# A change to a kernel

A Trainium2 kernel in Tile. Each change is traced through the code before it is run; then its result is given, and at the end why.

## The inputs

From the reference program:

~~~python
kernel_name = 'mk_conv_seq_d2_conv_nchw1024_0b55bf'
~~~

The reference program's inputs, by name, type and shape:

~~~text
x: float32 [4, 1024, 56, 56]
L0_conv_w1: float32 [256, 1024, 1, 1]
L0_conv_b1: float32 [256]
L0_conv_w_off: float32 [18, 256, 3, 3]
L0_conv_b_off: float32 [18]
L0_conv_w2: float32 [256, 256, 3, 3]
L0_conv_b2: float32 [256]
L0_conv_w3: float32 [1024, 256, 1, 1]
L0_conv_b3: float32 [1024]
L1_conv_w1: float32 [256, 1024, 1, 1]
L1_conv_b1: float32 [256]
L1_conv_g1: float32 [256]
L1_conv_be1: float32 [256]
L1_conv_w2: float32 [256, 256, 3, 3]
L1_conv_b2: float32 [256]
L1_conv_g2: float32 [256]
L1_conv_be2: float32 [256]
L1_conv_w3: float32 [1024, 256, 1, 1]
L1_conv_b3: float32 [1024]
L1_conv_g3: float32 [1024]
L1_conv_be3: float32 [1024]
L1_conv_residual_scale: float32 [1]
~~~

## The kernel

This version passes the check below. Parts that the changes do not touch are left out, as marked.

~~~python
from contextlib import ExitStack
import concourse.bass as bass
import concourse.tile as tile
from concourse import mybir
from concourse.masks import make_identity
from concourse._compat import with_exitstack
F32 = mybir.dt.float32
I32 = mybir.dt.int32
AF = mybir.ActivationFunctionType
ALU = mybir.AluOpType
N, CIN, H, W = 4, 1024, 56, 56
CB = 256
KC = CIN // 128
KB = CB // 128
HW = H * W
ROWS = 8
BLK = ROWS * W
NJ = H // ROWS
NB = N * NJ
PW = W + 2
TAPS = 9
OFFS = 2 * TAPS
QUADS = H // 4 // 2
HALF = 4 * QUADS
PIECE = QUADS * W
SEQ = (1, 2, 3, 4, 0, 5)
TARGET = (0, 0, 1, 2, 3, 3)
WIN = (2, 4, 5)
EARLY = (2, 4)
SIZES = (512, 512, 512, 512, 384, 384, 320)
STARTS = [sum(SIZES[:j]) for j in range(NJ)]
NTILES = (HW + 127) // 128
NT = 4
R2S = 5
# ... lines 35 to 44 left out
for _n, _k in (("a_b1", KB), ("a_b2", KB), ("a_b3", KC),
               ("b1", KB), ("g1", KB), ("be1", KB),
# ... lines 47 to 52 left out
def deform_bottleneck_then_bn_bottleneck(
# ... lines 54 to 64 left out
    chan: bass.AP,
    res_scale: bass.AP,
    out: bass.AP,
):
    nc = tc.nc
    const = ctx.enter_context(tc.tile_pool(name="const", bufs=1))
    dram = ctx.enter_context(tc.tile_pool(name="dram", bufs=1, space=bass.MemoryType.DRAM))
    x_v = x.rearrange("n (k p) h w -> n p k (h w)", p=128)
    out_v = out.rearrange("n (k p) h w -> n p k (h w)", p=128)
    x1_d = dram.tile([N, CIN, HW], F32, tag="x1_d", name="x1_d")
    x1_v = x1_d.rearrange("n (k p) q -> n p k q", p=128)
    u0_d = dram.tile([128, KB * 3 * CB], F32, tag="u0_d", name="u0_d")
    y1_d = dram.tile([N, CB, HW], F32, tag="y1_d", name="y1_d")
    y1_v = y1_d.rearrange("n (k p) q -> n p k q", p=128)
    tables = [
        dram.tile([TROWS, 2, CB], F32, tag=f"table{n}", name=f"table{n}") for n in range(N)
    ]
# ... lines 82 to 88 stand in the diff
    def cols(name, k):
        c = COLS[name]
# ... lines 91 to 98 stand in the diff
            nc.vector.bn_aggr(mv[:, i, :], stats[:, i])
        return scale_shift_of(mv[:, :, 0], mv[:, :, 1], k, g, be, name)
    def scale_shift_of(mean, var, k, g, be, name, bias=None):
        sc = const.tile([128, k], F32, tag=f"sc_{name}", name=f"sc_{name}")
        sh = const.tile([128, k], F32, tag=f"sh_{name}", name=f"sh_{name}")
        nc.scalar.activation(sc, var, AF.Sqrt, bias=eps_t)
        nc.vector.reciprocal(sc, sc)
        nc.vector.tensor_mul(sc, sc, g)
        if bias is None:
            nc.vector.tensor_mul(sh, mean, sc)
            nc.vector.tensor_sub(sh, be, sh)
        else:
            nc.vector.tensor_add(sh, mean, bias)
            nc.vector.tensor_sub(sh, bias, sh)
            nc.vector.tensor_mul(sh, sh, sc)
# ... lines 114 to 120 stand in the diff
    m_t = const.tile([128, 1], F32, tag="m_t", name="m_t")
    sp = const.tile([128, 1], F32, tag="sp", name="sp")
    nc.vector.tensor_scalar_mul(e_t, s_t, -1.0)
    nc.vector.tensor_tensor(e_t, e_t, s_t, ALU.min)
    nc.scalar.activation(e_t, e_t, AF.Exp)
    nc.vector.tensor_scalar_add(u_t, e_t, 1.0)
# ... lines 127 to 135 left out
    nc.vector.tensor_scalar_max(sp, s_t, 0.0)
# ... lines 137 to 139 left out
    us = {}
    with ExitStack() as l0:
        wp = l0.enter_context(tc.tile_pool(name="w_l0", bufs=1))
        l0a = ExitStack()
        wa = l0a.enter_context(tc.tile_pool(name="w_l0a", bufs=1, side="right"))
        xin = l0a.enter_context(tc.tile_pool(name="xin", bufs=4, side="right"))
        worka = l0a.enter_context(tc.tile_pool(name="work_a", bufs=1, side="right"))
        xres = l0.enter_context(tc.tile_pool(name="xres", bufs=5))
        gat = l0.enter_context(tc.tile_pool(name="gat", bufs=8))
        work = l0.enter_context(tc.tile_pool(name="work", bufs=2))
        w3p = l0.enter_context(tc.tile_pool(name="work3", bufs=3))
        positions = l0.enter_context(tc.tile_pool(name="positions", bufs=1))
# ... lines 152 to 157 stand in the diff
        boff = wp.tile([128, 2 * TAPS], F32, tag="boff", name="boff")
        w2 = wp.tile([128, 7, TAPS, 128], F32, tag="w2", name="w2")
        w3 = wp.tile([128, KB, CIN], F32, tag="w3", name="w3")
        c1w = wp.tile([128, KC, CB], F32, tag="c1w", name="c1w")
        def load_later():
            w2_v = a_w2.rearrange("(h p) t (o m) -> o h p t m", p=128, m=128)
# ... lines 164 to 172 left out
        pos = wp.tile([128, NTILES, TAPS, 2], F32, tag="pos", name="pos")
        pix_i = wp.tile([128, NTILES], I32, tag="pix_i", name="pix_i")
        nc.gpsimd.iota(pix_i, pattern=[[128, NTILES]], base=0, channel_multiplier=1)
        pix = wp.tile([128, NTILES], F32, tag="pix", name="pix")
        nc.vector.tensor_copy(pix, pix_i)
        row = wp.tile([128, NTILES, 2], F32, tag="row", name="row")
        late = wp.tile([128, NTILES], F32, tag="late", name="late")
        nc.vector.tensor_scalar(late, pix, 0.5, 1.0 / W, op0=ALU.add, op1=ALU.mult)
# ... lines 181 to 184 left out
        nc.vector.scalar_tensor_tensor(
            row[:, :, 1], row[:, :, 0], -float(W), pix, ALU.mult, ALU.add
        )
        for k in range(TAPS):
            for d, step in ((0, k // 3 - 1), (1, k % 3 - 1)):
                nc.vector.tensor_scalar(
                    pos[:, :, k, d], row[:, :, d], float(step), None, op0=ALU.add
                )
        def load_zeros():
            zero = w3p.tile([128, CB], F32, tag="s", name="zero", bufs=8)
            nc.vector.memset(zero[: PW + 2], 0.0)
            for n in range(N):
# ... lines 197 to 206 left out
        xts = {}
        def load_x(n, j, kk):
            if n == N:
                return
            if (n, j) == (0, 0):
                nc.sync.dma_start(w1[:, kk : kk + 2], w1_v[:, kk : kk + 2])
# ... lines 213 to 218 stand in the diff
            xts[n, j, kk] = xt
        zero_col = wp.tile([128, 1], F32, tag="zero_col", name="zero_col")
        nc.vector.memset(zero_col, 0.0)
        def begin_with(z, bias):
            nc.scalar.activation(
                z, zero_col.to_broadcast([128, z.shape[1]]), AF.Identity, bias=bias
            )
        BEGUN, LAST = "begun", "last"
        def run(jobs):
            next(jobs[0])
            yield BEGUN
            next(jobs[1])
            for i, job in enumerate(jobs):
                if i == len(jobs) - 1:
                    yield LAST
                yield from job
                if i + 2 < len(jobs):
                    next(jobs[i + 2])
        for i in range(2):
            z = psz.tile([128, 512], F32, tag="z", name=f"z_{i}")
            for c in range(4):
                nc.tensor.matmul(
                    z[:, c * 128 : (c + 1) * 128], ident, ident, start=(c == 0), stop=True,
                    skip_group_check=True,
                )
        def stage_a(n, j):
            b = n * NJ + j
            f = feat
            def clip(h, acc, bias):
                nc.scalar.activation(
                    f[:, h, :, 1 : 1 + W],
                    acc.rearrange("p (r w) -> p r w", w=W),
# ... lines 251 to 262 left out
            following = (n, j + 1) if j + 1 < NJ else (n + 1, 0)
            if n == 0:
                sums = [
                    pst.tile([128, 512], F32, tag=f"tap{2 * (j % 2) + h}", name=f"acc1_{b}_{h}")[
                        :, :BLK
                    ]
                    for h in range(KB)
                ]
# ... lines 271 to 278 stand in the diff
            else:
                def channels(h):
                    z = psz.tile([128, 512], F32, tag="z", name=f"acc1_{b}_{h}")[:, :BLK]
                    begin_with(z, col("a_b1", h))
                    yield
# ... lines 284 to 290 stand in the diff
                yield from run([channels(h) for h in range(KB)])
            if j > 1:
                yield from stage_b(n, j - 2)
            yield None
            ft = worka.tile([128, QFULL + 1, CB], F32, tag="ft", name=f"ft_{b}")
            for half in range(2):
                tp = ps1.tile([128, 2, CB], F32, tag="bank", name=f"ftp_{b}_{half}")
                for i in range(2):
                    t = 2 * half + i
                    m = 128 if t < QFULL else QREST
                    for h in range(KB):
                        fv = f[:, h].rearrange("p r w -> p (r w)")
                        nc.tensor.transpose(
                            tp[:m, i, h * 128 : (h + 1) * 128],
                            fv[:, t * 128 : t * 128 + m],
                            ident,
                        )
                yield CB
                if half == 0:
                    nc.scalar.copy(ft[:, 0:2, :], tp)
                else:
                    nc.scalar.copy(ft[:, 2, :], tp[:, 0, :])
                    nc.scalar.copy(ft[:QREST, 3, :], tp[:QREST, 1, :])
            q = PW * (ROWS * j + 1)
            for corner, s in enumerate((0, PW)):
                r = q - s + TPAD
                nc.sync.dma_start(
                    tables[n][r : r + QFULL * 128, corner, :].rearrange("(t p) c -> p t c", p=128),
                    ft[:, :QFULL, :],
                )
# ... lines 321 to 326 stand in the diff
                    nc.tensor.matmul(
                        pm[64 * h : 64 * h + 64, :],
                        woff[:, h, kj, :],
                        f[:, h, :, kj : kj + W],
                        start=(kj == 0),
                        stop=(kj == 2),
                    )
            yield 3 * BLK
            part = worka.tile([128, BLK], F32, tag="part", name=f"part_{b}")
            nc.scalar.copy(part, pm)
            for ki in range(3):
                y0, y1 = ROWS * j + 1 - ki, ROWS * (j + 1) + 1 - ki
                lo, hi = max(y0, 0), min(y1, H)
                for h in range(KB):
                    to = (3 * h + ki) * OFFS
                    at = 64 * h + ki * OFFS
                    nc.sync.dma_start(
                        offc[to : to + OFFS, lo * W : hi * W],
                        part[at : at + OFFS, (lo - y0) * W : (hi - y0) * W],
                    )
        def stage_b(n, j):
            t0 = STARTS[j] // 128
            nt = (SIZES[j] + 127) // 128
            wts[n, j] = positions.tile([128, 4, nt, TAPS], F32, tag=f"wts{j}", name=f"wts_{n}_{j}")
            idxs[n, j] = positions.tile([128, nt, TAPS], I32, tag=f"idxs{j}", name=f"idxs_{n}_{j}")
# ... lines 352 to 354 left out
            for t in range(nt):
                nc.tensor.transpose(
                    po[:, t],
                    offc[:, (t0 + t) * 128 : (t0 + t + 1) * 128],
                    ident[:rows, :rows],
                )
            yield nt * 128
            shape = [128, NT, TAPS, 2]
            o = work.tile(shape, F32, tag="o", name=f"o_{n}_{j}", bufs=1)[:, :nt]
            oi = work.tile(shape, I32, tag="oi", name=f"oi_{n}_{j}", bufs=1)[:, :nt]
            fl = work.tile(shape, F32, tag="fl", name=f"fl_{n}_{j}", bufs=1)[:, :nt]
            hi = work.tile(shape, F32, tag="hi", name=f"hi_{n}_{j}", bufs=1)[:, :nt]
            lo = work.tile(shape, F32, tag="lo", name=f"lo_{n}_{j}", bufs=1)[:, :nt]
            off = worka.tile([128, BLK], F32, tag="part", name=f"off_{n}_{j}")
# ... lines 369 to 377 left out
            nc.vector.tensor_scalar(o, o, -1.0, float(H), op0=ALU.max, op1=ALU.min)
            nc.vector.tensor_copy(oi, o)
            nc.vector.tensor_scalar(fl, oi, float(H - 1), None, op0=ALU.min)
# ... lines 381 to 387 left out
            nc.vector.scalar_tensor_tensor(
                o[:, :, :, 0], fl[:, :, :, 0], float(PW), fl[:, :, :, 1], ALU.mult, ALU.add
            )
            nc.vector.tensor_scalar(
                idxs[n, j], o[:, :, :, 0], float(PW + 1 + TPAD), None, op0=ALU.add
            )
        taps = [(n, j, k) for n in range(N) for j in range(NJ) for k in range(TAPS)]
        samples, turned, accs, r2s = {}, {}, {}, {}
        def sample(n, j, k):
            size = SIZES[j]
            for t in range((size + 127) // 128):
                m = min(128, size - t * 128)
                g = gat.tile([128, 4 * CB], F32, tag="g", name=f"g_{n}_{j}_{k}_{t}")
# ... lines 401 to 408 left out
                s = w3p.tile([128, CB], F32, tag="s", name=f"s_{n}_{j}_{k}_{t}", bufs=8)
                wt = wts[n, j][:m, :, t, k : k + 1]
                nc.scalar.activation(s[:m], g[:m, 0:CB], AF.Copy, scale=wt[:, 0])
                for corner in range(1, 4):
                    nc.vector.scalar_tensor_tensor(
                        s[:m],
                        g[:m, corner * CB : (corner + 1) * CB],
# ... lines 416 to 421 left out
        def turn(n, j, k):
            size = SIZES[j]
            half = size // 2
            sts = w3p.tile([128, 7, 256], F32, tag="sts", name=f"sts_{n}_{j}_{k}", bufs=2)
# ... lines 426 to 429 left out
            for t in range((size + 127) // 128):
                m = min(128, size - t * 128)
                s = samples.pop((n, j, k, t))
                for h in range(KB):
                    nc.tensor.transpose(
                        banks[h][:, t * 128 : t * 128 + m],
                        s[:m, h * 128 : (h + 1) * 128],
                        ident[:m, :m],
                    )
            for h, to in ((0, sts[:, 0:3:2, :half]), (1, sts[:, 3:5, :half])):
                nc.scalar.copy(to, banks[h][:, :size].rearrange("p (e q) -> p e q", e=2))
# ... lines 441 to 446 left out
        def tap(n, j, k):
            size = SIZES[j]
            half = size // 2
# ... lines 450 to 456 left out
            for i, (a, b) in enumerate(PRODUCTS):
                nc.tensor.matmul(
# ... lines 459 to 462 left out
                    stop=(k == TAPS - 1),
                    skip_group_check=True,
                )
            if k == TAPS - 1:
                r2 = work.tile([128, KB, 512], F32, tag="r2", name=f"r2_{n}_{j}", bufs=R2S)
                p3, p5, p4 = (
                    w3p.tile([128, CB], F32, tag="p", name=f"p{i}_{n}_{j}", bufs=3)[:, :half]
                    for i in (3, 5, 4)
                )
                r = [[r2[:, o, e * half : (e + 1) * half] for e in range(2)] for o in range(KB)]
                nc.scalar.copy(r2[:, 0, :size], accs[n, j][0][:, :size])
                nc.scalar.copy(p3, sums[2])
                nc.scalar.copy(p5, sums[3])
                nc.scalar.copy(r2[:, 1, :size], accs[n, j][2][:, :size])
# ... lines 477 to 485 left out
                for o in range(KB):
                    nc.scalar.activation(
                        r2[:, o, :size], r2[:, o, :size], AF.Relu, bias=col("a_b2", o)
                    )
                r2s[n, j] = r2
        def stage_c(n, j):
            b = n * NJ + j
            size = SIZES[j]
            blk = slice(STARTS[j], STARTS[j] + size)
            r2 = r2s.pop((n, j))
            xrs, x1ts, y1s = {}, {}, []
            def load(k):
                if k < KC:
                    xrs[k] = xres.tile([128, 512], F32, tag="xr", name=f"xr_{b}_{k}")[:, :size]
                    nc.sync.dma_start(xrs[k], x_v[n, :, k, blk])
            def wide(k):
                z = psz.tile([128, 512], F32, tag="z", name=f"pr_{b}_{k}")[:, :size]
                nc.scalar.copy(z, xrs[k])
                load(k + 5)
                yield
                for h in range(KB):
                    nc.tensor.matmul(
                        z,
                        w3[:, h, k * 128 : (k + 1) * 128],
                        r2[:, h, :size],
# ... lines 511 to 513 left out
                    )
                yield KB * size
                x1t = w3p.tile([128, 512], F32, tag="x1t", name=f"x1t_{b}_{k}", bufs=X1S)
                x1ts[k] = x1t = x1t[:, :size]
                nc.scalar.activation(x1t, z, AF.Relu, bias=col("a_b3", k))
                nc.sync.dma_start(x1_v[n, :, k, blk], x1t)
# ... lines 520 to 528 stand in the diff
                yield
                for i in range(KC // 2):
                    k = part * KC // 2 + i
                    nc.tensor.matmul(
                        z,
                        c1w[:, k, h * 128 : (h + 1) * 128],
                        x1ts[k],
                        start=False,
                        stop=(i == KC // 2 - 1),
                        skip_group_check=True,
# ... lines 539 to 547 stand in the diff
                + [first(h, 0) for h in range(KB)]
                + [wide(k) for k in range(KC // 2 + 1, KC)]
                + [first(h, 1) for h in range(KB)]
            )
# ... lines 552 to 557 stand in the diff
        def filters():
            pool = l1.enter_context(tc.tile_pool(name="filters", bufs=1, side="right"))
            many = KB * (HALF + 2) * W
            ends = pool.tile([128, many], F32, tag="rows", name="ends")
            each = KB * 3 * CB
            w_0, w_2 = ends[:, :each], ends[:, each : 2 * each]
            for p in range(1, 5):
                u[p] = pool.tile([128, KB, 3, CB], F32, tag=f"u{p}", name=f"u{p}")
# ... lines 566 to 569 left out
            yield
            stt = nc.vector.scalar_tensor_tensor
            nc.vector.tensor_add(u1, w_0, w_2)
            yield
            nc.vector.tensor_sub(u2, u3, u1)
            yield
            nc.vector.tensor_add(u1, u3, u1)
            yield
            nc.vector.tensor_scalar_mul(u2, u2, 1.0 / 6)
            nc.vector.tensor_scalar_mul(u1, u1, -1.0 / 6)
            yield
            stt(u4, w_2, 4.0, w_0, ALU.mult, ALU.add)
            yield
            stt(u3, u3, 2.0, u4, ALU.mult, ALU.add)
            yield
            stt(u4, u4, 2.0, u3, ALU.mult, ALU.subtract)
            yield
            nc.vector.tensor_scalar_mul(u3, u3, 1.0 / 24)
            nc.vector.tensor_scalar_mul(u4, u4, 1.0 / 24)
            yield
            nc.vector.tensor_scalar_mul(w_0, w_0, 0.25)
            nc.sync.dma_start(u0_d, w_0)
            yield
            flat = pool.tile([128, many], F32, tag="rows", name="rows")
            first_rows.append(flat.rearrange("p (h r w) -> p h r w", h=KB, w=W))
            raw_rows(first_rows[0][:, :, : HALF + 1], 0, 0)
            yield
# ... lines 597 to 602 stand in the diff
            yield
            nc.vector.tensor_add(w_1, w_1, us[p])
            nc.vector.tensor_scalar_mul(w_1, w_1, 0.5)
            yield
            nc.vector.tensor_sub(us[p], us[p], w_1)
            yield
        def raw_rows(to, n, half):
            lo = HALF * half
            for h in range(KB):
                nc.sync.dma_start(
                    to[:, h].rearrange("p r w -> p (r w)"),
                    y1_v[n, :, h, lo * W : (lo + HALF + 1 - half) * W],
                )
        for kk in range(0, KC, 2):
            load_x(0, 0, kk)
        woff_in = worka.tile([128, QFULL + 1, CB], F32, tag="ft", name="woff_in")
# ... lines 619 to 628 left out
        for kk in range(0, KC, 2):
            load_x(0, 1, kk)
        nc.sync.dma_start(boff, a_boff.to_broadcast([128, 2 * TAPS]))
        nc.vector.tensor_tensor(
            pos.rearrange("p t k d -> p t (k d)"),
            pos.rearrange("p t k d -> p t (k d)"),
            boff.rearrange("p (o c) -> p o c", o=1).to_broadcast([128, NTILES, 2 * TAPS]),
            ALU.add,
        )
        for j in range(NJ):
# ... lines 639 to 644 left out
        first_ones = [(n, j) for n in range(1, N) for j in range(NJ)]
        last_ones = []
        share = (
            len(first_ones) * (KB * KC * BLK + 3 * BLK + 2 * CB + NT * 128)
            + (N * HW - SIZES[-1]) * 2 * KB * KC
        ) / (N * HW * TAPS)
        running = []
        def due(n, j, k):
            if n + 1 == N or (j, k) != (NJ - 1, TAPS - 3):
                return False
            return (first_ones and first_ones[0][0] == n + 1) or {stage, upcoming} & set(running)
        def next_stage(n, j, passed):
            if first_ones and first_ones[0][0] == n + 1 and first_ones[0][1] <= j + 1:
                if first_ones[0][1] <= passed * (NJ + 1) or not last_ones:
                    running.append(stage_a(*first_ones.pop(0)))
                    return running[-1]
            if last_ones:
                return stage_c(*last_ones.pop(0))
            return None
        for _ in last_positions(0):
            pass
        ahead = iter(taps)
# ... lines 667 to 673 stand in the diff
            nxt = next(ahead, None)
# ... lines 675 to 688 stand in the diff
            while budget > 0 or due(n, j, k):
                if stage is None:
                    stage = waiting or upcoming
                    if stage is None:
                        stage = next_stage(n, j, passed)
                        if stage is None:
                            break
                    elif stage is upcoming:
                        upcoming = None
                cost = next(stage, 0)
                if cost == LAST:
                    upcoming = next_stage(n, j, passed)
                    if upcoming is not None:
                        next(upcoming)
                elif cost == 0:
                    if stage is waiting:
                        waiting = None
                    stage = None
                elif cost in (None, BEGUN):
                    if not due(n, j, k):
# ... lines 709 to 714 stand in the diff
            for at in stage:
                if at == LAST and last_ones:
# ... lines 717 to 723 stand in the diff
        psq = l1.enter_context(tc.tile_pool(name="psq", bufs=4, space=bass.MemoryType.PSUM))
        psb = l1.enter_context(tc.tile_pool(name="psb", bufs=4, space=bass.MemoryType.PSUM))
        wino = l1.enter_context(tc.tile_pool(name="wino", bufs=1))
        stt = nc.vector.scalar_tensor_tensor
        v, vs = [], []
        for p in range(6):
# ... lines 730 to 732 left out
            v.append(t)
            width = W if p in WIN else PW // 2
            vs.append(wino.tile([128, QUADS, KB, width], F32, tag=f"vs{p}", name=f"vs{p}"))
        u[0] = wino.tile([128, KB, 3, CB], F32, tag="u0", name="u0")
        nc.sync.dma_start(u[0], u0_d.rearrange("p (h j o) -> p h j o", h=KB, j=3))
        u[5] = wino.tile([128, KB, 3, CB], F32, tag="u5", name="u5")
        nc.sync.dma_start(u[5], b_w2.rearrange("(h p) (i j) o -> i p h j o", p=128, j=3)[2])
        for p in range(6):
            if p not in us:
                us[p] = wino.tile([128, KB, CB], F32, tag=f"us{p}", name=f"us{p}")
        sum_t = wino.tile([128, KB, QUADS, W], F32, tag="sum_t", name="sum_t")
        far_t = wino.tile([128, KB, QUADS, W], F32, tag="far_t", name="far_t")
        parts = [(n, half) for n in range(N) for half in range(2)]
        def by_rows(flat):
            return flat.rearrange("p (r h w) -> p r h w", h=KB, w=W)
        rows_t = first_rows[0]
        size = (HALF + 2) * KB * W
        first_d = by_rows(y2[N - 2].rearrange("p h q -> p (h q)")[:, :size])
        next_d = by_rows(rows_t.rearrange("p h r w -> p (h r w)"))
        edge = wino.tile([128, KB, W], F32, tag="edge", name="edge")
        def load(i):
            n, half = parts[i]
            d = next_d if i else first_d
            pieces = []
            if i == 0:
                for h in range(KB):
                    pieces.append((d[:, 1:, h, :], rows_t[:, h, : HALF + 1, :], h))
            else:
                lo = HALF * half
                land = y2[N - 1].rearrange("p h (r w) -> p h r w", w=W)[
                    :, :, lo : lo + HALF + 1 - half
                ]
                if half:
                    nc.sync.dma_start(edge, y1_v[n, :, :, (lo - 1) * W : lo * W])
                raw_rows(land, n, half)
                for h in range(KB):
                    if half:
                        pieces.append((d[:, 0, h, :], edge[:, h], h))
                    pieces.append((d[:, 1 : 1 + HALF + 1 - half, h, :], land[:, h], h))
            nc.gpsimd.memset(d[:, HALF + 1 if half else 0], 0.0)
            for to, of, h in pieces:
                for e in range(2):
                    c = slice(e * (W // 2), (e + 1) * (W // 2))
                    nc.scalar.activation(
                        to[..., c],
                        of[..., 1 - e : W : 2],
                        AF.Relu,
                        bias=sh1[:, h : h + 1],
                        scale=sc1[:, h : h + 1],
                    )
            return d
        def inputs(i, d, ps):
            half_c = PW // 2
            for p in ps:
                if p in WIN and i:
                    nc.gpsimd.memset(v[p][:, :, :, 0:1], 0.0)
            for hs in [slice(h, h + 1) for h in range(KB)] if i == 0 else [slice(0, KB)]:
                def row(r):
                    return d[:, r : r + 4 * (QUADS - 1) + 1 : 4, hs, :]
                def of(p):
                    return v[p][:, :, hs, 1 : 1 + W]
                if len(ps) == 2:
                    p, q = ps
                    x = of(q)
# ... lines 797 to 803 left out
                    stt(of(p), y, float(p + 1) / 2, x, ALU.mult, ALU.add)
                    stt(of(q), y, -float(p + 1) / 2, x, ALU.mult, ALU.add)
                else:
                    (p,) = ps
                    r = 0 if p == 0 else 1
                    stt(of(p), row(r + 2), -5.0, row(r + 4), ALU.mult, ALU.add)
                    stt(of(p), row(r), 4.0, of(p), ALU.mult, ALU.add)
                for p in ps:
                    if p in WIN:
                        x0, x1 = v[p][:, :, hs, 1:half_c], v[p][:, :, hs, half_c : 2 * half_c - 1]
                        nc.vector.tensor_add(vs[p][:, :, hs, : W // 2], x1, x0)
                        nc.vector.tensor_sub(vs[p][:, :, hs, W // 2 :], x0, x1)
                        x = v[p][:, :, hs].rearrange("p r h (e c) -> p r h e c", e=2)
                        to, nxt = x[..., : half_c - 1], x[..., 1:]
                        nc.vector.tensor_sub(to, nxt, to)
# ... lines 819 to 823 left out
        half_w = W // 2
        def rows_of(n, half, r):
            t = y2[n].rearrange("p o (r w) -> p o r w", w=W)
            r0 = HALF * half + r
            return t[:, :, r0 : r0 + 4 * (QUADS - 1) + 1 : 4, :]
        def halves(i, p):
            n, half = parts[i]
            to = rows_of(n, half, TARGET[p])
            return to[:, :, :, 0:W:2], to[:, :, :, 1:W:2]
# ... lines 833 to 835 left out
        def products(ps, terms, first=False, last=False, alone=False):
            for o in range(KB):
                of = slice(o * 128, (o + 1) * 128)
                pairs = [(wt[:, h, of], x[:, :, h]) for h in range(KB) for wt, x in terms]
                for j, (wt, x) in enumerate(pairs):
                    nc.tensor.matmul(
# ... lines 842 to 844 left out
                        start=first and j == 0 and (alone or o == 0),
# ... lines 846 to 848 left out
        def begin(i, p):
            even, odd = halves(i, p)
            q = bank(psq, "q", i, p, half_w)
            if p in WIN:
                products(q, [(us[p], vs[p][..., half_w:])], first=True)
                nc.scalar.activation(odd, q, AF.Copy, scale=-2.0)
                return q
            x0, x1 = v[p][..., : PW // 2], v[p][..., PW // 2 :]
            products(
                q,
                [(u[p][:, :, c], x1[..., c // 2 : c // 2 + half_w]) for c in (0, 2)],
                first=True,
            )
            b = bank(psb, "b", i, p, half_w + 1)
            products(b, [(u[p][:, :, 1], x0)], first=True, last=True, alone=True)
            for o in [slice(o, o + 1) for o in range(KB)] if p == 1 else [slice(0, KB)]:
                bias = col("b2", o.start) if p == 1 else 0.0
                nc.scalar.activation(odd[:, o], q[:, o], AF.Identity, bias=bias)
                nc.scalar.activation(
                    even[:, o], b[:, o, :, :half_w], AF.Identity, bias=bias, scale=-1.0
                )
            nc.vector.tensor_add(odd, odd, b[..., 1:])
            return q
        def middle(i, p, q):
            if p in WIN:
                even, _ = halves(i, p)
                products(q, [(u[p][:, :, 1], vs[p][..., :half_w])])
                nc.scalar.copy(even, q)
# ... lines 877 to 882 stand in the diff
                b = bank(psb, "b", i, p, half_w)
                products(b, [(u[p][:, :, 0], x0)], first=True, last=True, alone=True)
                nc.vector.tensor_add(odd, odd, q)
                nc.vector.tensor_sub(even, even, b)
            else:
                products(
                    q,
                    [(us[p], vs[p][..., :half_w]), (u[p][:, :, 2], vs[p][..., 1 : 1 + half_w])],
                    last=True,
# ... lines 892 to 902 stand in the diff
            elif p == 4:
                nc.vector.tensor_add(far_t, r[2], r[3])
                nc.vector.tensor_sub(r[3], r[2], r[3])
                for o in range(KB):
                    stt(r[2][:, o], far_t[:, o], 4.0, sum_t[:, o], ALU.mult, ALU.add)
                nc.vector.tensor_add(sum_t, sum_t, far_t)
# ... lines 909 to 919 stand in the diff
        ENDS = (0, len(parts) - 1)
        between = len(parts) - 2
        CUTS = 2
        moved = wino.tile([128, 2, KB, between * CUTS], F32, tag="moved", name="moved")
        mv_0 = wino.tile([128, KB, 2], F32, tag="mv_0", name="mv_0")
        away = wino.tile([128, KB], F32, tag="away", name="away")
        passed = wino.tile([128, HALF * W // CUTS], F32, tag="passed", name="passed")
        in_sum = wino.tile([128, 2, KB], F32, tag="in_sum", name="in_sum")
        def reference():
            for o in range(KB):
                nc.vector.bn_aggr(mv_0[:, o, :], y2_stats[:, o, 3 : 3 + 4 * 6])
            nc.vector.tensor_scalar_mul(away, mv_0[:, :, 0], -1.0)
        def passes(i):
            n, half = parts[i]
            size = HALF * W // CUTS
            for o in range(KB):
                for c in range(CUTS):
                    at = half * HALF * W + c * size
                    k = (i - 1) * CUTS + c
                    for f, func in enumerate((AF.Identity, AF.Square)):
                        nc.scalar.activation(
                            passed,
                            y2[n][:, o, at : at + size],
# ... lines 943 to 946 left out
                        yield
        def gather():
            count = float(between * HALF * W)
            whole = y2_stats[:, :, 0:3]
            nc.vector.tensor_reduce(in_sum, moved, mybir.AxisListType.X, ALU.add)
            nc.vector.memset(whole[:, :, 0], count)
            stt(whole[:, :, 1], in_sum[:, 0], 1.0 / count, mv_0[:, :, 0], ALU.mult, ALU.add)
            nc.vector.tensor_mul(in_sum[:, 0], in_sum[:, 0], in_sum[:, 0])
            stt(
                whole[:, :, 2], in_sum[:, 0], -1.0 / count, in_sum[:, 1], ALU.mult, ALU.add
            )
        ds = {0: load(0)}
# ... lines 959 to 967 stand in the diff
        for i, p in [(i, p) for i in range(len(parts)) for p in SEQ] + [(len(parts), None)]:
            begun = begin(i, p) if p is not None else None
            if before is not None:
                j, q, _ = before
                end(*before)
                if j + 1 < len(parts) and q in (2, 4, 0, 5):
                    inputs(j + 1, ds[j + 1], (q - 1, q) if q in (2, 4) else (q,))
                if q == SEQ[-1]:
                    if j == 0:
                        reference()
                    elif j not in ENDS:
# ... lines 979 to 981 left out
                if (j, q) == (len(parts) - 1, SEQ[-2]):
                    gather()
            if p is not None:
                middle(i, p, begun)
            if p == SEQ[0] and i + 1 < len(parts):
                ds[i + 1] = load(i + 1)
            before = (i, p, begun)
    sc2, sh2 = scale_shift(y2_stats, KB, cols("g2", KB), cols("be2", KB), "bn2")
    l3 = ExitStack()
    ps2 = l3.enter_context(tc.tile_pool(name="ps2_l1", bufs=1, space=bass.MemoryType.PSUM))
    ps1 = l3.enter_context(tc.tile_pool(name="ps1_l1", bufs=6, space=bass.MemoryType.PSUM))
    fin = ctx.enter_context(tc.tile_pool(name="fin", bufs=FIN))
    c3w = fin.tile([128, KB, CIN], F32, tag="c3w", name="c3w", bufs=1)
    nc.sync.dma_start(c3w, b_w3.rearrange("(h p) o -> p h o", p=128))
    quarter = c3w.rearrange("p h (r e m) -> p e h r m", e=2, m=128)
    c3s = fin.tile([128, 4, KC // 2, 128], F32, tag="c3s", name="c3s", bufs=1)
# ... lines 998 to 1002 left out
    def wide(n, j, k, name):
        pz = ps1.tile([128, BLK], F32, tag="bank", name=f"{name}_{n}_{j}_{k}")
        for h in range(KB):
            nc.tensor.matmul(
                pz,
                c3w[:, h, k * 128 : (k + 1) * 128],
                y2[n][:, h, j * BLK : (j + 1) * BLK],
# ... lines 1010 to 1013 left out
    stat = ctx.enter_context(tc.tile_pool(name="stat", bufs=1))
    gram = stat.tile([128, KB, KB, 128], F32, tag="gram", name="gram")
    both = stat.tile([128, KB, 2], F32, tag="both", name="both")
    ref, dev = both[:, :, 0], both[:, :, 1]
    ref_all = stat.tile([128, CB], F32, tag="ref_all", name="ref_all")
    ones = stat.tile([128, 1], F32, tag="ones", name="ones")
    nc.vector.memset(ones, 1.0)
    prod = stat.tile([128, KB, CIN], F32, tag="prod", name="prod")
    mom = stat.tile([128, 3, KC], F32, tag="mom", name="mom")
    chunks = [(n, at, min(128, HW - at)) for n in range(N) for at in range(0, HW, 128)]
# ... lines 1024 to 1036 stand in the diff
            nc.gpsimd.memset(yt[:, :, CB : CB + 1], 1.0)
            ms = [m for _, _, m in chunks[i : i + 2]]
            for c in range(2) if min(ms) < 128 else (slice(0, 2),):
                m = ms[c] if isinstance(c, int) else 128
                of = ref_all if isinstance(c, int) else (
                    ref_all.rearrange("p (o c) -> p o c", o=1).to_broadcast([128, 2, CB])
                )
                nc.vector.tensor_tensor(yt[:m, c, :CB], tp[:m, c, :], of[:m], ALU.subtract)
        def moments(i, yt):
            for c, (n, at, m) in enumerate(chunks[i : i + 2]):
                for h in range(KB):
                    nc.tensor.matmul(
                        acc_g[:, h, : CB + 1 - h * 128],
                        yt[:m, c, h * 128 : (h + 1) * 128],
                        yt[:m, c, h * 128 :],
# ... lines 1052 to 1054 left out
        def relu(n, at, to):
            for h in range(KB):
                ys = y2[n][:, h, at:to]
                nc.scalar.activation(
                    ys, ys, AF.Relu, bias=sh2[:, h : h + 1], scale=sc2[:, h : h + 1]
                )
        relu(0, 0, 128)
# ... lines 1062 to 1075 stand in the diff
        for i in range(0, len(chunks), 2):
            n, at, m = chunks[i + 1]
# ... lines 1078 to 1084 stand in the diff
            if before is not None:
                moments(*before)
            before = (i, yt)
        moments(*before)
        total = float(N * HW)
        nc.vector.tensor_scalar_mul(gram[:, 0], acc_g[:, 0, :CB].rearrange("p (b c) -> p b c", c=128), 1.0 / total)
        nc.vector.tensor_scalar_mul(gram[:, 1, 1], acc_g[:, 1, :128], 1.0 / total)
        nc.vector.tensor_scalar_mul(dev[:, 0:1], acc_g[:, 0, CB : CB + 1], 1.0 / total)
        nc.vector.tensor_scalar_mul(dev[:, 1:2], acc_g[:, 1, 128:129], 1.0 / total)
        nc.vector.tensor_add(ref, ref, dev)
        raw = {}
        def ahead(count):
            for _ in range(count):
                j, k = divmod(len(raw), KC)
                t = stat.tile([128, BLK], F32, tag=f"raw{j}_{k}", name=f"raw_{j}_{k}")
# ... lines 1100 to 1104 left out
        nc.tensor.transpose(mirror[:, :128], gram[:, 0, 1], ident)
# ... lines 1106 to 1108 left out
        def sums(k, at, of, by):
            for h in range(KB):
                nc.tensor.matmul(
                    pm3[:, k, at],
                    of[:, h, k * 128 : (k + 1) * 128],
                    ones if by is None else by[:, h],
# ... lines 1115 to 1137 left out
    sc3, sh3 = scale_shift_of(
        mom[:, 0], mom[:, 2], KC, cols("g3", KC), cols("be3", KC), "bn3", bias=cols("b3", KC)
# ... lines 1140 to 1145 left out
    def move(issue, k, two, t, store):
        for (n, j), of in [(two[0], t)] if neighbours(two) else zip(
            two, (t[:, :BLK], t[:, BLK:])
        ):
            blk = slice(j * BLK, j * BLK + of.shape[1])
            if store:
                issue(out_v[n, :, k, blk], of)
            else:
                issue(of, x1_v[n, :, k, blk])
    def load_x1(two, k):
        t = fin.tile([128, 2 * BLK], F32, tag="x1f", name=f"x1f_{two[0][0]}_{two[0][1]}_{k}")
        move(nc.sync.dma_start, k, two, t, False)
        return t
    def add(t, k, e, ps):
        to = t[:, e * BLK : (e + 1) * BLK]
        nc.vector.scalar_tensor_tensor(to, ps, sc3[:, k : k + 1], to, ALU.mult, ALU.add)
# ... lines 1162 to 1165 left out
    for n in range(N):
        twos += [((n, j), (n, j + 1)) for j in range(0, NJ - 1, 2)]
        if n % 2 == 0:
            twos.append(((n, NJ - 1), (n + 1, NJ - 1)))
    tsum = ctx.enter_context(tc.tile_pool(name="tsum", bufs=2))
    quarters = {}
    def sums_of_input(two):
        (b11, b21), (b12, b22) = (
            [y2[n][:, h, j * BLK : (j + 1) * BLK] for h in range(KB)] for n, j in two
        )
        t = tsum.tile([128, 4, BLK], F32, tag="t", name=f"t_{two[0][0]}_{two[0][1]}")
# ... lines 1177 to 1232 left out
    for i in range(len(pairs) + 1):
        now = None
        if i < len(pairs):
            two, r = pairs[i]
            now = Pair(i, two, r)
            at = twos.index(two) + 1
# ... lines 1239 to 1254 left out
def kernel(**inputs):
# ... lines 1256 to 1287 left out
    for name, v in laid.items():
        v = _np.ascontiguousarray(v)
        arrays[f"in_{name}_dram"] = v
        args.append(
            nc.dram_tensor(
# ... lines 1293 to 1295 left out
    args.append(nc.dram_tensor("out_0_dram", (N, CIN, H, W), F32, kind="ExternalOutput").ap())
# ... lines 1297 to 1300 left out
~~~

## The check

Each version is built for the chip and then run in the instruction-level simulator with its race detector on. The run must end, and the outputs must be finite and agree with the reference within bounds. A version can fail by a data race, a semaphore race, a deadlock, NaN or inf, wrong values, a read of memory that it has not written, or a refusal by the build. The simulator fills memory that was never written with NaN and refuses most reads of bytes that still belong to an earlier tile. Tile gives a tile its slot at its first write; tiles of one tag take their slots in the order in which the code first writes them, while other ready work may be reordered; a deadlock over slots is found when the kernel is built. The race detector takes semaphore waits and drains, with what follows from them, as order. Queue order serves between TensorE's matmuls and transposes, except in the row-tile case below; on another engine it does not order a compute instruction's write after an earlier compute instruction's read, whatever the distance. It also counts as data races, when nothing orders them, two engines on one PSUM bank and 32-partition quadrant, reads included; two matmuls from different row tiles of one tiling mode into one bank and quadrant; and two Pool instructions in which different Q7 cores both read or both write the same 16 partitions, the cores being counted from each operand's start partition. A wait on an engine's compute instruction covers its earlier compute instructions. Most reads of SBUF or PSUM bytes last written under another tensor's name are refused, padding included.

## Change 1, to the kernel above

~~~diff
--- before.py
+++ after.py
@@ -82,7 +82,7 @@
     ident = const.tile([128, 128], F32, tag="ident", name="ident")
     make_identity(nc, ident)
     ch = const.tile([128, NCOLS], F32, tag="ch", name="ch")
-    nc.sync.dma_start(ch, chan)
+    nc.scalar.dma_start(ch, chan)
     def col(name, k):
         c = COLS[name] + k
         return ch[:, c : c + 1]
@@ -91,8 +91,9 @@
         return ch[:, c : c + k]
     eps_t = const.tile([128, 1], F32, tag="eps", name="eps_t")
     nc.vector.memset(eps_t, EPS)
-    y1_stats = const.tile([128, KB, NB * 6], F32, tag="y1_stats", name="y1_stats")
-    y2_stats = const.tile([128, KB, 3 + 2 * 4 * 6], F32, tag="y2_stats", name="y2_stats")
+    y1_stats = const.tile([128, KB, (NB - 1) * 6], F32, tag="y1_stats", name="y1_stats")
+    y1_ends = const.tile([128, KB, 3 + 6], F32, tag="y1_ends", name="y1_ends")
+    y2_stats = const.tile([128, KB, 3 + (2 * 4 + 1) * 6], F32, tag="y2_stats", name="y2_stats")
     def scale_shift(stats, k, g, be, name):
         mv = const.tile([128, k, 2], F32, tag=f"mv_{name}", name=f"mv_{name}")
         for i in range(k):
@@ -114,7 +115,7 @@
             nc.vector.tensor_add(sh, sh, be)
         return sc, sh
     s_t = const.tile([128, 1], F32, tag="s_t", name="s_t")
-    nc.sync.dma_start(s_t, res_scale.to_broadcast([128, 1]))
+    nc.scalar.dma_start(s_t, res_scale.to_broadcast([128, 1]))
     e_t = const.tile([128, 1], F32, tag="e_t", name="e_t")
     u_t = const.tile([128, 1], F32, tag="u_t", name="u_t")
     d_t = const.tile([128, 1], F32, tag="d_t", name="d_t")
@@ -152,6 +153,7 @@
         pst = l0.enter_context(tc.tile_pool(name="pst", bufs=1, space=bass.MemoryType.PSUM))
         ps1 = l0.enter_context(tc.tile_pool(name="ps1", bufs=2, space=bass.MemoryType.PSUM))
         psz = l0.enter_context(tc.tile_pool(name="psz", bufs=2, space=bass.MemoryType.PSUM))
+        y1_t = [wp.tile([128, 512], F32, tag=f"y1_{h}", name=f"y1_{h}") for h in range(KB)]
         w1 = wa.tile([128, KC, CB], F32, tag="w1", name="w1")
         w1_v = a_w1.rearrange("(k p) o -> p k o", p=128)
         woff = wa.tile([128, KB, 3, 64], F32, tag="woff", name="woff")
@@ -213,6 +215,9 @@
             if n == 0:
                 xt = gat.tile([128, 4 * CB], F32, tag="g", name=f"xt_{n}_{j}_{kk}")
                 xt = xt[:, : 2 * BLK].rearrange("p (k q) -> p k q", k=2)
+            elif (n, j) == (1, 1):
+                xt = work.tile([128, KB, 512], F32, tag="r2", name=f"xt_{n}_{j}_{kk}", bufs=R2S)
+                xt = xt[:, :, :BLK]
             else:
                 xt = xin.tile([128, 2, BLK], F32, tag="xt", name=f"xt_{n}_{j}_{kk}")
             nc.sync.dma_start(xt, x_v[n, :, kk : kk + 2, j * BLK : (j + 1) * BLK])
@@ -271,8 +276,8 @@
                 for k in range(KC):
                     for h in range(KB):
                         product(h, k, sums[h], k == 0)
-                    if k % 2 and j + 2 <= NJ:
-                        load_x(*((0, j + 2) if j + 2 < NJ else (1, 0)), k - 1)
+                    if k % 2:
+                        load_x(*((0, j + 2) if j + 2 < NJ else (1, j + 2 - NJ)), k - 1)
                     yield KB * BLK
                 for h in range(KB):
                     clip(h, sums[h], col("a_b1", h))
@@ -284,7 +289,7 @@
                     for k in range(KC):
                         product(h, k, z, False)
                         if k % 2:
-                            if h == KB - 1:
+                            if h == KB - 1 and following != (1, 1):
                                 load_x(*following, k - 1)
                             yield 2 * BLK
                     clip(h, z, 0.0)
@@ -321,6 +326,7 @@
                 nc.sync.dma_start(
                     tables[n][r + QFULL * 128 : r + QB, corner, :], ft[:QREST, QFULL, :]
                 )
+            yield None
             pm = ps1.tile([128, BLK], F32, tag="bank", name=f"pm_{b}")
             for kj in range(3):
                 for h in range(KB):
@@ -520,9 +526,7 @@
             def first(h, part):
                 z = psz.tile([128, 512], F32, tag="z", name=f"acc3_{b}_{h}_{part}")[:, :size]
                 if part == 0:
-                    y1s.append(
-                        w3p.tile([128, 512], F32, tag="y1", name=f"y1_{b}_{h}", bufs=2)[:, :size]
-                    )
+                    y1s.append(y1_t[h][:, :size])
                     begin_with(z, col("b1", h))
                 else:
                     nc.scalar.copy(z, y1s[h])
@@ -539,9 +543,12 @@
                     )
                     if i % 2:
                         yield 2 * size
+                if part == 1:
+                    at = b * 6 if b < NB - 1 else 3
+                    to = y1_stats if b < NB - 1 else y1_ends
+                    nc.vector.bn_stats(to[:, h, at : at + 6], z)
                 nc.scalar.copy(y1s[h], z)
                 if part == 1:
-                    nc.vector.bn_stats(y1_stats[:, h, b * 6 : b * 6 + 6], y1s[h])
                     nc.sync.dma_start(y1_v[n, :, h, blk], y1s[h])
             jobs = (
                 [wide(k) for k in range(KC // 2 + 1)]
@@ -552,6 +559,14 @@
             for k in range(5):
                 load(k)
             yield from run(jobs)
+        def statistics():
+            mv = const.tile([128, KB, 2], F32, tag="mv_y1", name="mv_y1")
+            count = float(N * HW - SIZES[-1])
+            for h in range(KB):
+                nc.vector.bn_aggr(mv[:, h, :], y1_stats[:, h])
+            nc.vector.memset(y1_ends[:, :, 0], count)
+            nc.vector.tensor_copy(y1_ends[:, :, 1], mv[:, :, 0])
+            nc.vector.tensor_scalar_mul(y1_ends[:, :, 2], mv[:, :, 1], count)
         def last_positions(n):
             for j in (NJ - 2, NJ - 1):
                 yield from stage_b(n, j)
@@ -597,6 +612,10 @@
             for p in EARLY:
                 us[p] = pool.tile([128, KB, CB], F32, tag=f"us{p}", name=f"us{p}")
                 yield from column_filters(p)
+            for p in (1, 3):
+                us[p] = pool.tile([128, KB, CB], F32, tag=f"us{p}", name=f"us{p}")
+                nc.vector.tensor_add(us[p], u[p][:, :, 0], u[p][:, :, 1])
+                yield
         def column_filters(p):
             w_0, w_1, w_2 = (u[p][:, :, j] for j in range(3))
             nc.vector.tensor_add(us[p], w_0, w_2)
@@ -667,7 +686,7 @@
         sample(*next(ahead))
         sample(*next(ahead))
         turn(*taps[0])
-        stage, upcoming, extra, budget = None, None, None, 0.0
+        stage, upcoming, extra, done, budget = None, None, None, None, 0.0
         for i, (n, j, k) in enumerate(taps):
             if i + 1 < len(taps):
                 turn(*taps[i + 1])
@@ -675,14 +694,15 @@
             if nxt is not None:
                 sample(*nxt)
             tap(n, j, k)
-            if k == TAPS - 1:
-                last_ones.append((n, j))
+            if done is not None:
+                last_ones.append(done)
+            done = (n, j) if k == TAPS - 1 else None
             if (j, k) == (0, 0):
                 waiting = last_positions(n) if n else None
             if (n, j, k) == (N - 1, 1, 0):
                 l0a.close()
                 extra = filters()
-            if extra and k in (1, 4, 7):
+            if extra and k in (1, 3, 5, 7):
                 next(extra, None)
             budget += share * SIZES[j]
             passed = (STARTS[j] + SIZES[j] * k / TAPS) / HW
@@ -709,6 +729,7 @@
                         break
                 else:
                     budget -= cost
+        last_ones.append(done)
         while last_ones or stage or upcoming:
             if stage is None:
                 stage, upcoming = upcoming or stage_c(*last_ones.pop(0)), None
@@ -717,7 +738,9 @@
                     upcoming = stage_c(*last_ones.pop(0))
                     next(upcoming)
             stage = None
-    sc1, sh1 = scale_shift(y1_stats, KB, cols("g1", KB), cols("be1", KB), "bn1")
+            if upcoming and not last_ones:
+                statistics()
+    sc1, sh1 = scale_shift(y1_ends, KB, cols("g1", KB), cols("be1", KB), "bn1")
     y2p = ctx.enter_context(tc.tile_pool(name="y2", bufs=1))
     y2 = [y2p.tile([128, KB, HW], F32, tag=f"y2_{n}", name=f"y2_{n}") for n in range(N)]
     with l1:
@@ -877,6 +900,10 @@
         def end(i, p, q):
             n, half = parts[i]
             even, odd = halves(i, p)
+            closing = (i, p) == (len(parts) - 1, SEQ[-1])
+            if closing:
+                for to, c in ((odd, 1), (even, 0)):
+                    nc.vector.tensor_add(to, to, far_t[..., c:W:2])
             if p in WIN:
                 x0, x1 = v[p][..., :half_w], v[p][..., PW // 2 : PW // 2 + half_w]
                 products(q, [(u[p][:, :, 2], x1)], last=True)
@@ -892,11 +919,12 @@
                 )
                 nc.vector.tensor_sub(even, even, q)
             r = [rows_of(n, half, k) for k in range(4)]
-            def stats(k):
+            def stats(k, of=None, more=0):
                 if i in ENDS:
+                    of = r[k] if of is None else of
                     for o in range(KB):
-                        at = 3 + (ENDS.index(i) * 4 + k) * 6
-                        nc.vector.bn_stats(y2_stats[:, o, at : at + 6], r[k][:, o])
+                        at = 3 + (ENDS.index(i) * 4 + k + more) * 6
+                        nc.vector.bn_stats(y2_stats[:, o, at : at + 6], of[:, o])
             if p == 2:
                 nc.vector.tensor_add(sum_t, r[0], r[1])
                 nc.vector.tensor_sub(r[1], r[0], r[1])
@@ -909,11 +937,18 @@
                 for o in range(KB):
                     stt(far_t[:, o], r[3][:, o], 8.0, r[1][:, o], ALU.mult, ALU.add)
                     stt(r[1][:, o], r[3][:, o], 2.0, r[1][:, o], ALU.mult, ALU.add)
-                stats(1)
-                stats(2)
+                if i == 0:
+                    stats(1)
+                    stats(2)
             elif p == 0:
                 nc.vector.tensor_add(r[0], r[0], sum_t)
                 stats(0)
+                if i:
+                    stats(1)
+                    stats(2)
+            elif closing:
+                stats(3, even)
+                stats(3, odd, 1)
             elif p == 5:
                 nc.vector.tensor_add(r[3], r[3], far_t)
                 stats(3)
@@ -959,9 +994,9 @@
         for ps in ((1, 2), (3, 4), (0,), (5,)):
             inputs(0, ds[0], ps)
             for p in ps:
-                if p not in WIN:
+                if p == 0:
                     nc.vector.tensor_add(us[p], u[p][:, :, 0], u[p][:, :, 1])
-                elif p not in EARLY:
+                elif p in WIN and p not in EARLY:
                     for _ in column_filters(p):
                         pass
         before, passing = None, iter(())
@@ -1024,13 +1059,15 @@
     with ExitStack() as l2:
         pixp = l2.enter_context(tc.tile_pool(name="pixels", bufs=3))
         acc_g = ps2.tile([128, KB, 512], F32, tag="acc", name="acc_g")
-        def pixels(i):
+        def pixels(i, between=None):
             tp = ps1.tile([128, 2, CB], F32, tag="bank", name=f"tp_{i}")
             for c, (n, at, m) in enumerate(chunks[i : i + 2]):
                 for h in range(KB):
                     nc.tensor.transpose(
                         tp[:m, c, h * 128 : (h + 1) * 128], y2[n][:, h, at : at + m], ident
                     )
+                if c == 0 and between is not None:
+                    between()
             yt = pixp.tile([128, 2, CB + 1], F32, tag="ytp", name=f"ytp_{i}")
             return tp, yt
         def centred(i, tp, yt):
@@ -1062,14 +1099,15 @@
         nc.vector.tensor_reduce(ref, y2[0][:, :, :128], mybir.AxisListType.X, ALU.add)
         nc.vector.tensor_scalar_mul(ref, ref, 1.0 / 128)
         first = ps1.tile([128, 512], F32, tag="bank", name="first")
-        for h in range(KB):
-            nc.tensor.matmul(
-                first[:, h * 128 : (h + 1) * 128],
-                ref[:, h : h + 1].to_broadcast([128, 128]),
-                ident,
-                start=True,
-                stop=True,
-            )
+        def mean_row():
+            for h in range(KB):
+                nc.tensor.matmul(
+                    first[:, h * 128 : (h + 1) * 128],
+                    ref[:, h : h + 1].to_broadcast([128, 128]),
+                    ident,
+                    start=True,
+                    stop=True,
+                )
         relu(0, 128, BLK)
         done = 1
         before = None
@@ -1078,7 +1116,7 @@
             while done * BLK < n * HW + at + m:
                 relu(done // NJ, done % NJ * BLK, (done % NJ + 1) * BLK)
                 done += 1
-            tp, yt = pixels(i)
+            tp, yt = pixels(i, mean_row if i == 0 else None)
             if i == 0:
                 nc.vector.tensor_copy(ref_all, first[:, :CB])
             centred(i, tp, yt)
~~~

### Trace

**Step 1. The hunks in order.**
- `ch` and `s_t` loads move from `nc.sync` to `nc.scalar`.
- `y1_stats` shrinks to `(NB - 1) * 6` = 162 columns; new `y1_ends` [128, 2, 9]; `y2_stats` grows from 51 to 57 columns.
- `y1_t` replaces the rotating tag `y1` by one tile per `h`.
- The inputs of (1, 1) go to tag `r2`, and their loads move into the n = 0 loop.
- `yield None` is added before `pm`.
- `first` takes `bn_stats` from PSUM `z`; block 27 goes to `y1_ends[:, h, 3:9]`.
- New `statistics()` writes `y1_ends[:, :, 0:3]`.
- `filters` also makes `us[1]`, `us[3]`; `extra` is stepped four times per block.
- `last_ones` receives a block one tap later through `done`.
- `statistics()` is called in the tail loop; `scale_shift` reads `y1_ends`.
- `end` gets `closing`; statistics of rows 1 to 3 of the last part move.
- `mean_row` is issued between the transposes of pixel tile 0.

**Step 2. DMA queues.** Both scalar-queue loads are plain fp32 copies, which the Trainium skill's DMA page allows from ACT. Tile supplies the waits for their readers. Closed.

**Step 3. (1, 1) inputs.** In n = 0, j = 5 loads (1, 0) and j = 6 gives `(1, j + 2 - NJ)` = (1, 1). Four `r2` tiles of [128, 2, 512] are written, cut to BLK = 448. `r2` for (0, 0) takes the fifth slot; (0, 1) needs one back. `stage_a(1, 1)` may start while j = 0, since `first_ones[0][1] <= j + 1`, so the slots can be freed before (0, 1) ends. In `channels`, h = KB - 1 skips the load for `following == (1, 1)`, so nothing is loaded twice. Closed.

**Step 4. `bn_stats` from `z`.** VectorE may read PSUM, with one PSUM input. The ScalarE copy of `z` follows in the same bank; Tile serializes two engines on a bank. `y1_t[h]` is written at part 0, read at part 1, rewritten and stored; the next block's write waits for the DMA by Tile's tracking. Block 26 writes columns 156 to 161 of 162. Closed.

**Step 5. Who writes `y1_ends[:, :, 0:3]`?** Only `statistics()`, and it has one call: `if upcoming and not last_ones:` after `stage = None` in the tail loop. `upcoming` there must be the stage of block (3, 6). It is set either by the main loop or by `if at == LAST and last_ones:` in the tail. So block (3, 5) must still have its LAST ahead when the tail begins. This depends on the budget.

**Step 6. Stage costs.** `stage_c`: eight `wide` at 2·size and four `first` at two yields of 2·size, in all 32·size. `stage_a` for n > 0: 16·448 + 3·448 + 2·256 = 9024, plus `stage_b` at nt·128.
`share` numerator: 21·(7168 + 1344 + 512 + 512) = 200256, plus (12544 - 320)·32 = 391168, sum 591424. Divided by 112896, `share` = 5.2387.
Over all taps exactly 591424 is added. True cost of everything but the last `stage_c`: `stage_b` per image is (4·4 + 3·3)·128 = 3200 against 3584 assumed, so 3·384 = 1152 less. Thus the budget exceeds the cost through (3, 5) by 1152. Nothing printed clips `budget`; each `break` carries it on.

**Step 7. Is there idle time near the end?** After n = 2 the given budget is 443598; the first stages take 199104 - 768 = 198336, leaving 245262, or about 7664 of 9408 pixels of `stage_c`. A backlog of 1744 pixels enters n = 3. Through (3, 5), 2816·1.473 - 24 = 4125 pixels are worked, so about 1744 + 2816 - 4125 = 435 remain, of which 384 are block (3, 5). Work is always available, so each tap drains the budget to zero or below, except for a break on BEGUN or None, which is made up at the next tap.

**Step 8. The taps of (3, 6).** Each adds 320·5.2387 = 1676. At k = 0 `done` = (3, 5) enters `last_ones`; it is soon popped. Relative to the end of its stage, the cumulative budget is 1152 - 1676 = -524 after k = 7 and +1152 after k = 8. Its LAST comes before the last job, of 4·384 = 1536 units, at -1536. So LAST is met at k = 7 or before. There `upcoming = next_stage(n, j, passed)`: `first_ones` is empty and `last_ones` is empty, so it returns None. At k = 8 `next(stage, 0)` gives 0, and `stage` becomes None; `next_stage` gives None again and the loop breaks.

Might the (3, 6) entry be in time? `done` becomes (3, 6) only at k = 8 and is appended after the whole loop, by `last_ones.append(done)`. No.

**Step 9. The tail.** It starts with `last_ones` = [(3, 6)], `stage` None, `upcoming` None. `stage, upcoming = upcoming or stage_c(*last_ones.pop(0)), None` starts (3, 6). At its LAST `last_ones` is empty, so `upcoming` stays None. Afterwards `if upcoming and not last_ones` is false and the loop ends. `statistics()` has not been called.
Even if (3, 5) were unfinished after k = 8, its LAST is past, and the result is the same. Left-out lines inside `stage_b` would need over 2600 more units of cost to alter this; no printed yield suggests them.

**Step 10. The consequence.** `scale_shift(y1_ends, ...)` runs `bn_aggr` over `stats[:, i]`, all nine columns. Columns 3:9 come from block 27; columns 0:3 have no writer. `y1_ends` is a `const` tile under its own tag, so these bytes were never written and hold the simulator's NaN fill; `sc1` and `sh1` depend on them.

**Step 11. The remaining places.** `extra` has 24 steps from (3, 1) on; printed yields come to about 19, so `us[1]` and `us[3]` are made. `closing` adds `far_t`, final after end(7, 4), to row 3 before the other sums; `stats(3, odd, 1)` writes columns 51 to 56 of 57. `mean_row` reads `ref` after its reductions, writes its own bank and precedes the copy into `ref_all`. The `us` guard `p == 0` leaves 1 and 3 to `filters`. These close.

**Step 12. Weighing.** One fault stands: `statistics()` is skipped by the schedule that the printed costs give, in Python and independent of run timing. The forecast is a read of never-written columns of `y1_ends` in `bn_aggr`, with a NaN report as its other possible face. The remaining doubt is a cost in left-out lines.

Verdict before the run: it reads memory that it has not written, or goes out of bounds (chance of passing: 8 in 100).

### Result

The version read memory that it had not written, or went out of bounds.

~~~text
RuntimeError: Attempt to read data for sbuf tensor y1_ends_77 (id: 10) accessed memory that's partially uninitialized
~~~

## Trying a fix

Steps 5, 8, 9 and 10 found this fault: the uninitialized part of `y1_ends_77` is columns 0:3, whose only writer, `statistics()`, is skipped. The call must depend on taking the last block as `stage`, whether it was begun as `upcoming` or is popped there.

~~~diff
--- before.py
+++ after.py
@@ -734,4 +734,6 @@
             if stage is None:
                 stage, upcoming = upcoming or stage_c(*last_ones.pop(0)), None
+                if not last_ones:
+                    statistics()
             for at in stage:
                 if at == LAST and last_ones:
@@ -739,6 +741,4 @@
                     next(upcoming)
             stage = None
-            if upcoming and not last_ones:
-                statistics()
     sc1, sh1 = scale_shift(y1_ends, KB, cols("g1", KB), cols("be1", KB), "bn1")
     y2p = ctx.enter_context(tc.tile_pool(name="y2", bufs=1))
~~~

Block (3, 6) enters `last_ones` only just before the tail, so an empty list after the assignment means that it is `stage` and that block 26 has written its statistics. This holds once on every path, before `scale_shift`. `mv_y1` adds 16 bytes per partition before padding, a small risk in space. A fault in the later parts, which the first run did not reach, such as the new `closing` sums, weighs more. Chance of passing: 87 in 100.

The patched version passed the check.

The run confirms that the first three columns of `y1_ends` are now written before they are read, and that nothing the fault hid fails the check; the patched version was not run on a chip. The patch cures the fault, adds no wait beyond the data's own, and gives up nothing of the change: the 27 blocks are still aggregated before the last `stage_c` is issued. No hunk was tested alone.

## Why change 1 failed

The rule is the message's: for most reads, the one here included, bytes that nothing has written may not be read. `bn_aggr` in `scale_shift` takes whole rows of its statistics tile, so every group of columns in that tile needs a writer on the path that the schedule takes. The message names no instruction, but `y1_ends` is new in this change, and in the diff and `scale_shift` only `bn_aggr` reads it.

Before the change, each block's own `bn_stats` filled its columns of `y1_stats`, whatever order the budget gave the stages.

By the code a chip would be harmed: the statistics of 27 blocks never reach `sc1` and `sh1`, and whatever lay in those bytes does (not run).

The trace in hindsight. Steps 8 and 9 decided it, and they hold: `LAST` of (3, 5) falls before (3, 6) enters `last_ones`.

Step 5 is false where it lets the main loop set `upcoming` to the stage of (3, 6): `last_ones.append(done)` adds that block only after the loop, as step 8 says. Only the tail could set it, so the outcome is unchanged.

Step 7 is false in "443598": three quarters of 591424 is 443568. Its "245262" is therefore 245232, about 7663.5 pixels; the backlog stays near 1744, so nothing downstream moves. The margins 1152, 1536 and 524 recount correctly.

The doubt about costs in left-out lines of `stage_b` (step 9) is settled as far as the outcome goes: the columns were unwritten. Step 11's "about 19" yields rested partly on left-out lines of `filters`; the pass of the patched version agrees with it. The trace named no second fault, and none showed.

To carry over. When a write is moved into a helper that a software schedule calls under a condition, run the schedule's budget to its end and check that the condition holds on the path taken, in particular when the same change also delays what feeds that condition.
